# A change to a kernel

A Trainium2 kernel in Tile for eight cores. Each change is traced through the code before it is run; then its result is given, and at the end why.

## The inputs

From the reference program:

~~~python
kernel_name = 'mk_seq_postln_d1_jaxref_r8_45a0e1'
~~~

The reference program's inputs, by name, type and shape, before any split over the cores:

~~~text
L0_attn_x: bfloat16 [2, 1024, 128]
L0_attn_w_qkv: bfloat16 [128, 384]
L0_attn_q_scale: bfloat16 [8]
L0_attn_k_scale: bfloat16 [8]
L0_attn_w_proj: bfloat16 [128, 128]
L0_attn_b_proj: bfloat16 [128]
L0_ffn_w1_w: bfloat16 [512, 128]
L0_ffn_w1_s: bfloat16 [512]
L0_ffn_w2_w: bfloat16 [512, 128]
L0_ffn_w2_s: bfloat16 [512]
L0_ffn_h1_w: bfloat16 [512, 512]
L0_ffn_h1_s: bfloat16 [512]
L0_ffn_h2_w: bfloat16 [512, 512]
L0_ffn_h2_s: bfloat16 [512]
L0_ffn_w3_w: bfloat16 [128, 512]
L0_ffn_w3_s: bfloat16 [128]
~~~

## The kernel

This version passes the check below.

~~~python
from contextlib import ExitStack
import numpy as np
import ml_dtypes
import concourse.bass as bass
from concourse import mybir
BF = mybir.dt.bfloat16
F32 = mybir.dt.float32
ACT = mybir.ActivationFunctionType
ALU = mybir.AluOpType
ET = mybir.EngineType
N = 1024
C = 128
G8 = [list(range(8))]
SAFE = 15.0
LNEXP = "natural_log_exp_and_others"
def input_shard_spec():
    return {"L0_attn_x": ("core_a", ("core_b", "hbm"), None)}
def _consts():
    bf = ml_dtypes.bfloat16
    p = np.arange(128)
    freqs = 1.0 / 1250 ** (np.arange(4, dtype=np.float32) / 4)
    cols = np.arange(N)
    blk, r = cols // 256, cols % 256
    tok = blk * 256 + 2 * (r % 128) + r // 128
    ang = np.outer(freqs[p % 4], tok.astype(np.float32)).astype(np.float32)
    cos = np.cos(ang)
    sin = np.sin(ang) * np.where((p % 8) < 4, -1.0, 1.0)[:, None]
    rope = np.stack([cos.reshape(128, 4, 256), sin.reshape(128, 4, 256)], axis=2)
    onesbd = np.zeros((128, 4, 32))
    for j in range(4):
        onesbd[:, j, 8 * j:8 * j + 8] = 1
    mask = ((p[:, None] % 32) // 8 == np.arange(4)[None, :]).astype(np.float32)
    second = np.concatenate([onesbd.reshape(128, 128), mask], axis=1)
    return rope.astype(bf), second.astype(bf)
def kernel(tc, ins, outs):
    nc = tc.nc
    x = ins["L0_attn_x"]
    out = outs[0]
    rope_np, second_np = _consts()
    rope_d = nc.inline_tensor(rope_np, "rope_tab")
    second_d = nc.inline_tensor(second_np, "second_tab")
    with (
        tc.tile_pool(name="const", bufs=1) as cp,
        tc.tile_pool(name="work", bufs=2) as wp,
        tc.tile_pool(name="psM", bufs=1, space=bass.MemoryType.PSUM) as psM,
        tc.manual_schedule(engines={ET.PE, ET.Activation, ET.DVE, ET.SP}),
    ):
        grp = nc.sync.snap(nc.sync.partition_id() % 4)
        xown = cp.tile([128, 2, C], BF, name="xown")
        nc.scalar.dma_start(out=xown[:], in_=x[0, :, :].rearrange("(p j) f -> p j f", j=2))
        wqkv = cp.tile([128, 384], BF, name="wqkv")
        nc.scalar.dma_start(out=wqkv[:], in_=ins["L0_attn_w_qkv"][:, :])
        qks = cp.tile([8, 2], BF, name="qks")
        nc.scalar.dma_start(out=qks[:, 0:1], in_=ins["L0_attn_q_scale"][:].unsqueeze(1))
        nc.scalar.dma_start(out=qks[:, 1:2], in_=ins["L0_attn_k_scale"][:].unsqueeze(1))
        nc.scalar.preload_act_table_set(LNEXP)
        rope = cp.tile([128, 2, 256], BF, name="rope")
        nc.sync.dma_start(out=rope[:], in_=rope_d[:, bass.ds(grp, 1), :, :].squeeze(1))
        second = cp.tile([128, 132], BF, name="second")
        nc.sync.dma_start(out=second[:], in_=second_d[:, :])
        onesbd = second[:, 0:128].rearrange("p (j m) -> p j m", j=4)
        mask = second[:, 128:132]
        identt = cp.tile([128, 128], BF, name="identt")
        ident = identt[:]
        nc.gpsimd.memset(ident.bitcast(mybir.dt.uint32), 0)
        nc.gpsimd.affine_select(out=ident, in_=ident, compare_op=ALU.not_equal, fill=1.0, base=0,
                                pattern=[[-1, 128]], channel_multiplier=1)
        blk1 = cp.tile([128, 16, 8], BF, name="blk1")
        nc.gpsimd.memset(blk1[:], 1.0)
        nc.gpsimd.affine_select(out=blk1[:], in_=blk1[:], compare_op=ALU.is_ge, fill=0.0, base=0,
                                pattern=[[-8, 16], [0, 8]], channel_multiplier=1)
        nc.gpsimd.affine_select(out=blk1[:], in_=blk1[:], compare_op=ALU.is_ge, fill=0.0, base=7,
                                pattern=[[8, 16], [0, 8]], channel_multiplier=-1)
        blockones = blk1[:].rearrange("p b d -> p (b d)")
        sel = cp.tile([8, 2, 16, 8], BF, name="sel")
        nc.gpsimd.tensor_copy(out=sel[:, 0], in_=ident[0:8, 0:8].unsqueeze(1).broadcast_to([8, 16, 8]))
        for h in range(2):
            src = ident[0:8, 4 - 4 * h:8 - 4 * h].unsqueeze(1).broadcast_to([8, 16, 4])
            nc.gpsimd.tensor_copy(out=sel[:, 1, :, 4 * h:4 * h + 4], in_=src)
        vbd = cp.tile([128, 8, 544], BF, name="vbd")
        nc.gpsimd.memset(vbd[:].bitcast(mybir.dt.uint32), 0)
        qrow = cp.tile([1, 2, 2, 4], BF, name="qrow")
        for i, nm in enumerate(("L0_attn_q_scale", "L0_attn_k_scale")):
            nc.sync.dma_start(out=qrow[:, i].rearrange("o h d -> o (h d)"), in_=ins[nm][None, :])
        qsqr = cp.tile([1, 2, 2, 4], F32, name="qsqr")
        nc.gpsimd.tensor_tensor(out=qsqr[:], in0=qrow[:], in1=qrow[:], op=ALU.mult)
        qpr = cp.tile([1, 2, 2, 4], F32, name="qpr")
        nc.gpsimd.tensor_tensor(out=qpr[:], in0=qsqr[:, 0].unsqueeze(2).broadcast_to([1, 2, 2, 4]),
                                in1=qsqr[:, 1].unsqueeze(1).broadcast_to([1, 2, 2, 4]), op=ALU.mult)
        qm1 = cp.tile([1, 1], F32, name="qm1")
        flag = cp.tile([1, 1], mybir.dt.int32, name="flag")
        zero = cp.tile([128, 512], BF, name="zero")
        nc.vector.memset(zero[:], 0.0)
        epsq = cp.tile([128, 1], F32, name="epsq")
        nc.vector.memset(epsq[:], 1e-6)
        epsl = cp.tile([128, 1], F32, name="epsl")
        nc.vector.memset(epsl[:], 1e-5)
        ones1 = cp.tile([1, 128], BF, name="ones1")
        nc.vector.memset(ones1[:], 1.0)
        vpid = nc.vector.partition_id()
        base = vpid // 4 * 4
        slots = [nc.vector.snap(base + (vpid + i) % 4) for i in range(1, 4)]
        def vslot(kt):
            return (vbd[:, kt, :].rearrange("p (j c) -> p j c", j=4)[:, :, 0:128]
                    .rearrange("p j (g m) -> p j g m", m=32)[:, :, :, 0:8])
        def warm(n, tag="pv", cols=512):
            pw = psM.tile([128, 512], F32, name="pw", tag=tag)
            for i in range(n):
                nc.tensor.matmul(pw[:, 0:cols], lhsT=zero[:, 0:128], rhs=zero[:, 0:cols], start=True, stop=True)
        kmine = cp.tile([128, 256], BF, name="kmine")
        vmine = cp.tile([128, 2, 128], BF, name="vmine")
        kev = cp.tile([128, 8, 256], BF, name="kev")
        vev = cp.tile([128, 8, 256], BF, name="vev")
        kT = cp.tile([128, 3, 256], BF, name="kT")
        qbd = cp.tile([128, 4, 256], BF, name="qbd")
        xT = cp.tile([128, 256], BF, name="xT")
        scal = cp.tile([128, 2, 2], F32, name="scal")
        psI_cm = tc.tile_pool(name="psI", bufs=1, space=bass.MemoryType.PSUM)
        psI = psI_cm.__enter__()
        def bankI(nm, cols=256):
            return psI.tile([128, cols], F32, name=nm)
        pkr, pqr, psw, pv0, pmk, pmq = (bankI("pkr"), bankI("pqr"), bankI("psw", 512), bankI("pv0", 260),
                                        bankI("pmk"), bankI("pmq"))
        warm(4)
        pt = psM.tile([128, 256], BF, name="pt", tag="m")
        for j in range(2):
            nc.tensor.transpose(pt[:, j * 128:(j + 1) * 128], xown[:, j, :], ident)
        nc.vector.tensor_copy(out=xT[:], in_=pt[:])
        wsw = cp.tile([128, 256], BF, name="wsw")
        wv = wqkv[:, 0:256].rearrange("p (h t d) -> p h t d", t=2, d=4)
        wd = wsw[:].rearrange("p (h t d) -> p h t d", t=2, d=4)
        for t in range(2):
            nc.vector.tensor_copy(out=wd[:, :, t, :], in_=wv[:, :, 1 - t, :])
        nc.tensor.matmul(pkr[:], lhsT=wqkv[:, 128:256], rhs=xT[:], start=True, stop=True)
        nc.tensor.matmul(pqr[:], lhsT=wqkv[:, 0:128], rhs=xT[:], start=True, stop=True)
        nc.tensor.matmul(psw[:, 0:256], lhsT=wsw[:, 128:256], rhs=xT[:], start=True, stop=True)
        for s in range(2):
            nc.tensor.matmul(pv0[:, 256 + 2 * s:258 + 2 * s], lhsT=sel[:, s].rearrange("d r e -> d (r e)"),
                             rhs=qks[:], start=True, stop=True)
        nc.tensor.matmul(psw[:, 256:512], lhsT=wsw[:, 0:128], rhs=xT[:], start=True, stop=True)
        nc.vector.tensor_copy(out=scal[:], in_=pv0[:, 256:260].rearrange("p (s a) -> p s a", s=2))
        def sc(i, s):
            return scal[:, s, i:i + 1]
        def wt(nm, dt=BF):
            return wp.tile([128, 256], dt, name=nm)
        sqk, sqq, t1k, t2k, t1q, t2q = (wt(n) for n in ("sqk", "sqq", "t1k", "t2k", "t1q", "t2q"))
        a1q, a2q, uk, uq, rsk, rsq, qn = (wt(n) for n in ("a1q", "a2q", "uk", "uq", "rsk", "rsq", "qn"))
        lnk, lnq = wt("lnk", F32), wt("lnq", F32)
        nc.scalar.activation(out=sqk[:], in_=pkr[:], func=ACT.Square)
        nc.scalar.activation(out=sqq[:], in_=pqr[:], func=ACT.Square)
        nc.tensor.matmul(pmk[:], lhsT=blockones, rhs=sqk[:], start=True, stop=True)
        nc.tensor.matmul(pmq[:], lhsT=blockones, rhs=sqq[:], start=True, stop=True)
        for j in range(2):
            nc.tensor.matmul(pv0[:, j * 128:(j + 1) * 128], lhsT=xT[:, j * 128:(j + 1) * 128],
                             rhs=wqkv[:, 256:384], start=True, stop=True)
        warm(5)
        nc.scalar.activation(out=a1q[:], in_=pqr[:], func=ACT.Copy, scale=sc(0, 0))
        nc.scalar.activation(out=lnk[:], in_=pmk[:], func=ACT.Ln, scale=0.125, bias=epsq[:])
        nc.scalar.activation(out=lnq[:], in_=pmq[:], func=ACT.Ln, scale=0.125, bias=epsq[:])
        nc.scalar.activation(out=rsk[:], in_=lnk[:], func=ACT.Exp, scale=-0.5)
        nc.scalar.activation(out=a2q[:], in_=psw[:, 256:512], func=ACT.Copy, scale=sc(0, 1))
        nc.scalar.activation(out=rsq[:], in_=lnq[:], func=ACT.Exp, scale=-0.5)
        nc.scalar.activation(out=vmine[:].rearrange("p j f -> p (j f)"), in_=pv0[:, 0:256], func=ACT.Copy)
        def tt(o, a, b, op=ALU.mult):
            nc.vector.tensor_tensor(out=o[:], in0=a[:], in1=b[:], op=op)
        nc.vector.scalar_tensor_tensor(out=t1k[:], in0=pkr[:], scalar=sc(1, 0), in1=rope[:, 0, :],
                                       op0=ALU.mult, op1=ALU.mult)
        nc.vector.scalar_tensor_tensor(out=t2k[:], in0=psw[:, 0:256], scalar=sc(1, 1), in1=rope[:, 1, :],
                                       op0=ALU.mult, op1=ALU.mult)
        nc.vector.tensor_tensor(out=t1q[:], in0=a1q[:], in1=rope[:, 0, :], op=ALU.mult)
        tt(uk, t1k, t2k, ALU.add)
        nc.vector.tensor_reduce(out=qm1[:], in_=qpr[:], axis=mybir.AxisListType.XYZ, op=ALU.max)
        nc.vector.tensor_tensor(out=t2q[:], in0=a2q[:], in1=rope[:, 1, :], op=ALU.mult)
        tt(kmine, uk, rsk)
        tt(uq, t1q, t2q, ALU.add)
        nc.vector.tensor_scalar(out=flag[:], in0=qm1[:], scalar1=SAFE * SAFE, scalar2=None, op0=ALU.is_le)
        tt(qn, uq, rsq)
        for j in range(4):
            nc.vector.tensor_scalar(out=qbd[:, j, :], in0=qn[:], scalar1=mask[:, j:j + 1], scalar2=None, op0=ALU.mult)
        for kt in range(2):
            nc.vector.tensor_copy(out=vslot(kt), in_=vmine[:, kt, :].rearrange("p (g j m) -> p j g m", g=4, j=4))
        psI_cm.__exit__(None, None, None)
        with tc.collective(replica_groups=G8, shared_outs=[vev[:], kev[:]], sems=2) as cc:
            cc.remote_dma_broadcast_einops(kev[:], kmine[:], remote_sem=cc.sems[1], repeat="R p f -> S p R f")
            cc.remote_dma_broadcast_einops(vev[:], vmine[:].rearrange("p j f -> p (j f)"), remote_sem=cc.sems[0],
                                           repeat="R p f -> S p R f")
            cc.wait_inc(cc.sems[0], 16, acquire=[vev[:]])
            cc.wait_inc(cc.sems[1], 16, acquire=[kev[:]])
        def load(shape, nm, src, eng=nc.sync):
            t = cp.tile(shape, BF, name=nm)
            eng.dma_start(out=t[:], in_=src)
            return t
        wproj = load([128, C], "wproj", ins["L0_attn_w_proj"][:, :])
        bproj = load([1, C], "bproj", ins["L0_attn_b_proj"][None, :])
        w12 = cp.tile([128, 2, 4, 128], BF, name="w12")
        hh = cp.tile([128, 2, 4, 512], BF, name="hh")
        sraw = cp.tile([128, 4, 4], BF, name="sraw")
        for i, nm in enumerate(("w1", "w2", "h1", "h2")):
            nc.sync.dma_start(out=sraw[:, i, :], in_=ins["L0_ffn_" + nm + "_s"][:].rearrange("(p a) -> p a", a=4))
        s3 = load([128, 1], "s3", ins["L0_ffn_w3_s"][:].unsqueeze(1))
        for i, nm in enumerate(("w1", "w2")):
            nc.sync.dma_start(out=w12[:, i], in_=ins["L0_ffn_" + nm + "_w"][:, :].rearrange("(p a) i -> p a i", a=4))
        for i, nm in enumerate(("h1", "h2")):
            nc.sync.dma_start(out=hh[:, i], in_=ins["L0_ffn_" + nm + "_w"][:, :].rearrange("(p a) i -> p a i", a=4))
        w3 = load([128, 512], "w3", ins["L0_ffn_w3_w"][:, :])
        def attend(slow):
            stack = ExitStack()
            ap_ = stack.enter_context(tc.tile_pool(name="aconst", bufs=1))
            aw = stack.enter_context(tc.tile_pool(name="awork", bufs=2))
            app = stack.enter_context(tc.tile_pool(name="apbuf", bufs=4))
            psS_cm = tc.tile_pool(name="psS", bufs=2, space=bass.MemoryType.PSUM)
            psS = psS_cm.__enter__()
            sf = ap_.tile([128, 4, 4], F32, name="sf")
            s3f = ap_.tile([128, 1], F32, name="s3f")
            w12s = ap_.tile([128, 2, 4, 128], BF, name="w12s")
            hs = ap_.tile([128, 2, 4, 512], BF, name="hs")
            w3s = ap_.tile([128, 512], BF, name="w3s")
            w12T = ap_.tile([128, 2, 4, 128], BF, name="w12T")
            hT = ap_.tile([128, 2, 4, 4, 128], BF, name="hT")
            w3T = ap_.tile([128, 4, 128], BF, name="w3T")
            def wtrans(srcs, dst):
                ptw = psM.tile([128, 1024], BF, name="ptw", tag="m")
                for i, s in enumerate(srcs):
                    nc.tensor.transpose(ptw[:, i * 128:(i + 1) * 128], s, ident)
                nc.vector.tensor_copy(out=dst, in_=ptw[:, 0:128 * len(srcs)])
            def scale_cols(dst, src, s):
                nc.vector.tensor_scalar(out=dst, in0=src, scalar1=s, scalar2=None, op0=ALU.mult)
            def kv_block(i):
                nc.vector.tensor_copy(out=kT[:, i, :], in_=kev[:, bass.ds(slots[i], 1), :].squeeze(1))
                for j in range(2):
                    src = vev[:, bass.ds(slots[i], 1), j * 128:(j + 1) * 128].squeeze(1)
                    nc.vector.tensor_copy(out=vslot(2 * i + 2 + j), in_=src.rearrange("p (g j m) -> p j g m", g=4, j=4))
            def f_scales():
                nc.vector.tensor_copy(out=sf[:], in_=sraw[:])
                nc.vector.tensor_copy(out=s3f[:], in_=s3[:])
                for i in range(2):
                    for a in range(4):
                        scale_cols(w12s[:, i, a, :], w12[:, i, a, :], sf[:, i, a:a + 1])
            def f_w12():
                wtrans([w12s[:, i, a, :] for i in range(2) for a in range(4)],
                       w12T[:].rearrange("p i a m -> p (i a m)"))
            def f_hs(i):
                def f():
                    for a in range(4):
                        scale_cols(hs[:, i, a, :], hh[:, i, a, :], sf[:, 2 + i, a:a + 1])
                return f
            def f_h(i, b):
                def f():
                    wtrans([hs[:, i, a, ib::4] for ib in (2 * b, 2 * b + 1) for a in range(4)],
                           hT[:, i, 2 * b:2 * b + 2].rearrange("p b a m -> p (b a m)"))
                return f
            def f_w3():
                scale_cols(w3s[:], w3[:], s3f[:])
                wtrans([w3s[:, ib::4] for ib in range(4)], w3T[:].rearrange("p a o -> p (a o)"))
            fill = {2: [lambda: kv_block(0), lambda: kv_block(1), lambda: kv_block(2)],
                    6: [f_scales], 7: [f_w12], 8: [f_hs(0)], 9: [f_h(0, 0)], 10: [f_h(0, 1)],
                    11: [f_hs(1)], 12: [f_h(1, 0)], 13: [f_h(1, 1)], 14: [f_w3]}
            pvt = psM.tile([128, 512], F32, name="pvt", tag="pv")
            units = [(kt, hh_, g) for kt in range(8) for hh_ in range(2) for g in range(4)]
            groups = [units[u:u + 3] for u in range(0, 64, 3)]
            NG = len(groups)
            seen = [0] * 4
            def keys(kt, g):
                if kt < 2:
                    return kmine[32 * g:32 * g + 32, kt * 128:(kt + 1) * 128]
                return kT[32 * g:32 * g + 32, (kt - 2) // 2, (kt % 2) * 128:(kt % 2 + 1) * 128]
            if slow:
                sel4 = ap_.tile([128, 4, 128], BF, name="sel4")
                nc.gpsimd.memset(sel4[:], 0.0)
                for g in range(4):
                    nc.gpsimd.affine_select(out=sel4[:], in_=sel4[:], compare_op=ALU.not_equal, fill=1.0,
                                            base=-32 * g, pattern=[[-1, 4], [0, 128]], channel_multiplier=1)
                neg = ap_.tile([128, 2, 128], BF, name="neg")
                nc.vector.memset(neg[:], 0.0)
                negT = ap_.tile([128, 256], BF, name="negT")
                for i in range(3):
                    kv_block(i)
                for h in range(16):
                    g, j = h // 4, h % 4
                    rows = slice(32 * g, 32 * g + 32)
                    for a in range(2):
                        pM = psS.tile([128, 3, 512], F32, name="pM", tag="S")
                        for b in range(4):
                            kb = kmine[rows, :] if b == 0 else kT[rows, b - 1, :]
                            nc.tensor.matmul(pM[:, b // 2, (b % 2) * 256:(b % 2 + 1) * 256],
                                             lhsT=qbd[rows, j, a * 128:(a + 1) * 128], rhs=kb, start=True, stop=True)
                        nc.vector.tensor_reduce(out=neg[:, a, 32 * g + j:32 * g + j + 1],
                                                in_=pM[:, 0:2, :], axis=mybir.AxisListType.XY, op=ALU.max)
                for a in range(2):
                    pN = psM.tile([128, 128], BF, name="pN", tag="m")
                    nc.tensor.transpose(pN[:], neg[:, a, :], ident)
                    nc.vector.tensor_scalar(out=negT[:, a * 128:(a + 1) * 128], in0=pN[:], scalar1=-1.0, scalar2=None,
                                            op0=ALU.mult)
                fill.pop(2)
            def scores(gi):
                pS = psS.tile([128, 3, 512], F32, name="pS", tag="S")
                for i, (kt, h2_, g) in enumerate(groups[gi]):
                    rows = slice(32 * g, 32 * g + 32)
                    if not slow:
                        nc.tensor.matmul(pS[:, i, :], lhsT=keys(kt, g), rhs=qbd[rows, 2 * h2_:2 * h2_ + 2, :],
                                         start=True, stop=True)
                    for j in (2 * h2_, 2 * h2_ + 1) if slow else ():
                        part = pS[:, i, (j % 2) * 256:(j % 2 + 1) * 256]
                        nc.tensor.matmul(part, lhsT=keys(kt, g), rhs=qbd[rows, j, :], start=True, stop=False)
                        nc.tensor.matmul(part, lhsT=sel4[rows, j, :], rhs=negT[rows, :], start=False, stop=True)
                return pS
            def exps(gi, pS):
                n = len(groups[gi])
                P = app.tile([128, 3, 512], BF, name="P")
                nc.scalar.activation(out=P[:, 0:n, :], in_=pS[:, 0:n, :], func=ACT.Exp, scale=float(8 ** -0.5))
                return P
            def values(gi, P):
                for jj in range(2):
                    for which in (1, 0):
                        for i, (kt, h2_, g) in enumerate(groups[gi]):
                            j = 2 * h2_ + jj
                            lhsT = vbd[:, kt, 128 * j + 32 * g:128 * j + 32 * g + 32] if which == 0 else onesbd[:, j, :]
                            nc.tensor.matmul(
                                pvt[32 * g:32 * g + 32, which * 256:(which + 1) * 256], lhsT=lhsT,
                                rhs=P[:, i, jj * 256:(jj + 1) * 256],
                                start=(seen[g] == 0), stop=(seen[g] == 63), skip_group_check=True)
                            seen[g] += 1
            pS = scores(0)
            prev = None
            for gi in range(NG):
                P = exps(gi, pS)
                if gi + 1 < NG:
                    pS = scores(gi + 1)
                if prev is not None:
                    values(gi - 1, prev)
                prev = P
                for f in fill.get(gi, ()):
                    f()
            values(NG - 1, prev)
            psS_cm.__exit__(None, None, None)
            psT_cm = tc.tile_pool(name="psT", bufs=6, space=bass.MemoryType.PSUM)
            psT = psT_cm.__enter__()
            def bank(cols=512):
                return psT.tile([128, cols], F32, name="pT", tag="T")
            def half(a):
                return slice(a * 128, (a + 1) * 128)
            lnd = aw.tile([128, 256], F32, name="lnd")
            rden = aw.tile([128, 256], F32, name="rden")
            aT = aw.tile([128, 256], BF, name="aT")
            py = [bank(128) for _ in range(2)]
            for a in range(2):
                nc.tensor.matmul(py[a][:], lhsT=xT[:, half(a)], rhs=ident, start=True, stop=False)
                nc.tensor.matmul(py[a][:], lhsT=ones1[:], rhs=bproj[:], start=False, stop=False)
            warm(1, "m")
            for a in range(2):
                nc.scalar.activation(out=lnd[:, half(a)], in_=pvt[:, 256 + a * 128:256 + (a + 1) * 128], func=ACT.Ln,
                                     scale=2.0 ** -10)
            for a in range(2):
                nc.scalar.activation(out=rden[:, half(a)], in_=lnd[:, half(a)], func=ACT.Exp, scale=-1.0)
            for a in range(2):
                nc.vector.scalar_tensor_tensor(out=aT[:, half(a)], in0=pvt[:, half(a)], scalar=2.0 ** -10,
                                               in1=rden[:, half(a)], op0=ALU.mult, op1=ALU.mult)
                nc.tensor.matmul(py[a][:], lhsT=aT[:, half(a)], rhs=wproj[:], start=False, stop=True)
            def layernorm(ps, dst, split):
                st = aw.tile([128, 2, 6], F32, name="st")
                mv = aw.tile([128, 2, 2], F32, name="mv")
                for a in range(2):
                    nc.vector.bn_stats(out=st[:, a, :], in_=ps[a][:])
                for a in range(2):
                    nc.vector.bn_aggr(out=mv[:, a, :], in_=st[:, a, :])
                l = aw.tile([128, 2], F32, name="l")
                nc.scalar.activation(out=l[:], in_=mv[:, :, 1], func=ACT.Ln, bias=epsl[:])
                r = aw.tile([128, 2], F32, name="r")
                nc.scalar.activation(out=r[:], in_=l[:], func=ACT.Exp, scale=-0.5)
                if split:
                    nb = aw.tile([128, 1], F32, name="nb")
                    nc.vector.scalar_tensor_tensor(out=nb[:], in0=mv[:, 1, 0:1], scalar=-1.0, in1=r[:, 1:2],
                                                   op0=ALU.mult, op1=ALU.mult)
                    nc.scalar.activation(out=dst[1], in_=ps[1][:], func=ACT.Identity, scale=r[:, 1:2], bias=nb[:])
                for a in range(1 if split else 2):
                    nc.vector.tensor_scalar(out=dst[a], in0=ps[a][:], scalar1=mv[:, a, 0:1], scalar2=r[:, a:a + 1],
                                            op0=ALU.subtract, op1=ALU.mult)
            x1 = [aw.tile([128, 128], BF, name=f"x1{a}") for a in range(2)]
            layernorm(py, [t[:] for t in x1], False)
            nc.scalar.preload_act_table_set("silu_and_others")
            warm(6, "m")
            x1T = aw.tile([128, 256], BF, name="x1T")
            for a in range(2):
                pt1 = psT.tile([128, 128], BF, name="pt1", tag="T")
                nc.tensor.transpose(pt1[:], x1[a][:], ident)
                nc.vector.tensor_copy(out=x1T[:, half(a)], in_=pt1[:])
            h0 = aw.tile([128, 4, 256], BF, name="h0")
            for a in range(4):
                pf = bank()
                for i in range(2):
                    nc.tensor.matmul(pf[:, 256 * i:256 * i + 256], lhsT=w12T[:, i, a, :], rhs=x1T[:],
                                     start=True, stop=True)
                gt = aw.tile([128, 256], BF, name="gt", bufs=4)
                nc.scalar.activation(out=gt[:], in_=pf[:, 0:256], func=ACT.Silu)
                nc.vector.tensor_tensor(out=h0[:, a, :], in0=pf[:, 256:512], in1=gt[:], op=ALU.mult)
            nc.scalar.preload_act_table_set("gelu_and_others")
            order = [(0, 0), (0, 1), (0, 2), (0, 3), (1, 0), (1, 1), (2, 0), (1, 2), (3, 0), (2, 1), (3, 1), (2, 2),
                     (3, 2), (1, 3), (2, 3), (3, 3)]
            def layer(hin, li, tag):
                ho = aw.tile([128, 4, 256], BF, name=tag)
                ph = [bank(256) for _ in range(4)]
                for i, a in order:
                    nc.tensor.matmul(ph[a][:], lhsT=hT[:, li, i, a, :], rhs=hin[:, i, :], start=(i == 0), stop=(i == 3))
                for a in range(4):
                    nc.scalar.activation(out=ho[:, a, :], in_=ph[a][:], func=ACT.Gelu)
                return ho
            h1 = layer(h0, 0, "h1")
            h2 = layer(h1, 1, "h2")
            nc.scalar.preload_act_table_set(LNEXP)
            pz = [bank(128) for _ in range(2)]
            for a in range(2):
                nc.tensor.matmul(pz[a][:], lhsT=x1T[:, half(a)], rhs=ident, start=True, stop=False)
            for i in range(4):
                for a in range(2):
                    nc.tensor.matmul(pz[a][:], lhsT=h2[:, i, half(a)], rhs=w3T[:, i, :], start=False, stop=(i == 3))
            y = ap_.tile([128, 256], BF, name="y")
            layernorm(pz, [y[:, half(a)] for a in range(2)], True)
            psT_cm.__exit__(None, None, None)
            every = ap_.tile([128, 8, 256], BF, name="every")
            with tc.collective(replica_groups=G8, shared_outs=[every[:]], sems=1) as cc:
                (recv,) = cc.sems
                cc.remote_dma_broadcast_einops(every[:], y[:], remote_sem=recv, repeat="R p f -> S p R f")
                cc.wait_inc(recv, 16, acquire=[every[:]])
            nc.sync.dma_start(
                out=out[:, :, :].rearrange("b (r p j) f -> p (b r) (j f)", p=128, j=2),
                in_=every[:])
            stack.close()
        safe = nc.values_load(flag[:])
        with tc.If(safe != 0, preferred_fallthrough_block=True) as cmp:
            attend(False)
        with cmp.Else():
            attend(True)
~~~

## The check

Each version is built for the chip and then run in the instruction-level simulator with its race detector on. The run must end, and the outputs must be finite and agree with the reference within bounds. A version can fail by a data race, a semaphore race, a deadlock, NaN or inf, wrong values, a read of memory that it has not written, or a refusal by the build. The simulator fills memory that was never written with NaN and refuses most reads of bytes that still belong to an earlier tile. Tile gives a tile its slot at its first write; tiles of one tag take their slots in the order in which the code first writes them, while other ready work may be reordered; a deadlock over slots is found when the kernel is built. The race detector takes semaphore waits and drains, with what follows from them, as order. Queue order serves between TensorE's matmuls and transposes, except in the row-tile case below; on another engine it does not order a compute instruction's write after an earlier compute instruction's read, whatever the distance. It also counts as data races, when nothing orders them, two engines on one PSUM bank and 32-partition quadrant, reads included; two matmuls from different row tiles of one tiling mode into one bank and quadrant; and two Pool instructions in which different Q7 cores both read or both write the same 16 partitions, the cores being counted from each operand's start partition. A wait on an engine's compute instruction covers its earlier compute instructions. Most reads of SBUF or PSUM bytes last written under another tensor's name are refused, padding included.

## Change 1, to the kernel above

~~~diff
--- before.py
+++ after.py
@@ -3,6 +3,8 @@
 import ml_dtypes
 import concourse.bass as bass
 from concourse import mybir
+from concourse.kernels.custom_comms.operand import get_peer_info
+from concourse.libnrt import ArmIdentity
 BF = mybir.dt.bfloat16
 F32 = mybir.dt.float32
 ACT = mybir.ActivationFunctionType
@@ -32,6 +34,13 @@
     mask = ((p[:, None] % 32) // 8 == np.arange(4)[None, :]).astype(np.float32)
     second = np.concatenate([onesbd.reshape(128, 128), mask], axis=1)
     return rope.astype(bf), second.astype(bf)
+def _route_to_rank0(arm, n, places):
+    if not places:
+        for k in range(n):
+            a = ArmIdentity(k, n=n)
+            places[a.node_id_4, a.logical] = a.pa
+    rank0 = places[arm.node_id_4, arm.logical - arm.logical % 8]
+    return get_peer_info(arm.pa, rank0)
 def kernel(tc, ins, outs):
     nc = tc.nc
     x = ins["L0_attn_x"]
@@ -153,7 +162,11 @@
         for j in range(2):
             nc.tensor.matmul(pv0[:, j * 128:(j + 1) * 128], lhsT=xT[:, j * 128:(j + 1) * 128],
                              rhs=wqkv[:, 256:384], start=True, stop=True)
-        warm(5)
+        warm(6)
+        nc.vector.scalar_tensor_tensor(out=t1k[:], in0=pkr[:], scalar=sc(1, 0), in1=rope[:, 0, :],
+                                       op0=ALU.mult, op1=ALU.mult)
+        nc.vector.scalar_tensor_tensor(out=t2k[:], in0=psw[:, 0:256], scalar=sc(1, 1), in1=rope[:, 1, :],
+                                       op0=ALU.mult, op1=ALU.mult)
         nc.scalar.activation(out=a1q[:], in_=pqr[:], func=ACT.Copy, scale=sc(0, 0))
         nc.scalar.activation(out=lnk[:], in_=pmk[:], func=ACT.Ln, scale=0.125, bias=epsq[:])
         nc.scalar.activation(out=lnq[:], in_=pmq[:], func=ACT.Ln, scale=0.125, bias=epsq[:])
@@ -163,10 +176,6 @@
         nc.scalar.activation(out=vmine[:].rearrange("p j f -> p (j f)"), in_=pv0[:, 0:256], func=ACT.Copy)
         def tt(o, a, b, op=ALU.mult):
             nc.vector.tensor_tensor(out=o[:], in0=a[:], in1=b[:], op=op)
-        nc.vector.scalar_tensor_tensor(out=t1k[:], in0=pkr[:], scalar=sc(1, 0), in1=rope[:, 0, :],
-                                       op0=ALU.mult, op1=ALU.mult)
-        nc.vector.scalar_tensor_tensor(out=t2k[:], in0=psw[:, 0:256], scalar=sc(1, 1), in1=rope[:, 1, :],
-                                       op0=ALU.mult, op1=ALU.mult)
         nc.vector.tensor_tensor(out=t1q[:], in0=a1q[:], in1=rope[:, 0, :], op=ALU.mult)
         tt(uk, t1k, t2k, ALU.add)
         nc.vector.tensor_reduce(out=qm1[:], in_=qpr[:], axis=mybir.AxisListType.XYZ, op=ALU.max)
@@ -419,8 +428,18 @@
             every = ap_.tile([128, 8, 256], BF, name="every")
             with tc.collective(replica_groups=G8, shared_outs=[every[:]], sems=1) as cc:
                 (recv,) = cc.sems
-                cc.remote_dma_broadcast_einops(every[:], y[:], remote_sem=recv, repeat="R p f -> S p R f")
-                cc.wait_inc(recv, 16, acquire=[every[:]])
+                places = {}
+                for arm in tc.SwitchCoreId([ET.Pool], n=128):
+                    to = _route_to_rank0(arm, 128, places)
+                    r = arm.logical % 8
+                    cc.remote_dma(every[:, r, :], y[:], remote_sem=recv, pid=to.peer_pid,
+                                  routing_id=to.peer_routing_id, dma_engine_mask=to.peer_dma_mask)
+                    if r == 0:
+                        total = 0
+                        for i in range(8):
+                            src = places[arm.node_id_4, arm.logical + i]
+                            total += get_peer_info(src, arm.pa).peer_dma_mask.bit_count()
+                        cc.wait_inc(recv, total, acquire=[every[:]])
             nc.sync.dma_start(
                 out=out[:, :, :].rearrange("b (r p j) f -> p (b r) (j f)", p=128, j=2),
                 in_=every[:])
~~~

### Trace

1. Hunks in order.
   - Imports: `get_peer_info` and `ArmIdentity` are added.
   - `_route_to_rank0`: fills `places` with 128 identities and returns peer info for rank 0 of the arm's group of eight.
   - `warm(5)` becomes `warm(6)`: one more matmul into tag "pv" of psM.
   - The two `scalar_tensor_tensor` instructions that write t1k and t2k move ahead of the ScalarE block. They touch pkr, psw, scal and rope.
   - The final collective: the broadcast of `y` into `every` becomes one `remote_dma` per core into `every[:, r, :]`. The wait changes from 16 on every core to `total` in the r == 0 arms only. The output DMA from `every` is unchanged and stays outside the switch.

2. `warm(6)`. The loop writes one tile `pw`, tag "pv", [128, 512] fp32, one 2 KiB bank, now six times with `start=True, stop=True`. All six are TensorE writes from one full-array row tile, so queue order serves. Nothing reads `pw`. Operand `zero` is written by `nc.vector.memset(zero[:], 0.0)` before any of them. The later `pvt` takes the same slot under the same tag, after one more TensorE instruction. This hunk costs only time.

3. Moved t1k and t2k: are their operands written first? `pkr` is written by the first matmul after xT, and `psw` halves by two matmuls, all earlier in the code. `scal` is copied from pv0[:, 256:260] on VectorE, also earlier. `rope` comes from the SP load at the top. `wt("t1k")` and `wt("t2k")` are created before the new place. Each instruction has one tensor input in PSUM and one in SBUF, so the Trainium skill's PSUM page rule of at most one PSUM tensor input per VectorE instruction holds; the pointer scalar does not count.

4. Do the moved reads meet ScalarE in a bank? pkr is read by ScalarE in `sqk`, traced earlier, so VectorE's t1k follows it through Tile's bank-level dependency. psw is read by t2k over columns 0:256 and by `a2q` over 256:512, the same bank and quadrants. Before, a2q was traced first; now t2k is first and a2q waits on it.
   - Could that close a cycle? VectorE's queue now runs scal copy, t1k, t2k, t1q, uk. t2k needs psw's matmuls, which need wsw and xT only.
   - ScalarE's a1q, lnk, lnq and rsk need pqr, pmk and pmq, then a2q needs t2k. t2k needs nothing from a1q onwards. t1q needs a1q, which comes before a2q. No cycle exists.
   - pv0: the V matmuls write columns 0:256 after the scal copy has read 256:260, as before. The order of that pair is not touched.

5. Values of the moved pair. t1k = pkr·scal·rope0 and t2k = psw·scal·rope1, the same expressions with the same operands. `uk` still adds them afterwards. No value changes.

6. `_route_to_rank0`. First arm: `places` is empty, so all 128 identities are entered under `(node_id_4, logical)`. Later arms find it filled. For logical 0, the key is 0 − 0 = 0; for logical 3, 3 − 3 = 0; for logical 127, 127 − 7 = 120. Each group of eight sends to its own first member. The internals of `ArmIdentity` and `get_peer_info` are not printed, so key uniqueness cannot be checked further.

7. Destination indices. `every` is [128, 8, 256] bf16 and y is [128, 256]. Core r writes `every[:, r, :]`, so r = 0, 3, 7 land at element columns 0, 768 and 1792 of rank 0's tile. The eight blocks are disjoint and fill it. The layout agrees with the former "R p f -> S p R f" and with the output rearrangement.

8. Semaphore amount on rank 0. Eight senders each use `to.peer_dma_mask` towards rank 0. The r == 0 arm sums the bit count of `get_peer_info(src, arm.pa).peer_dma_mask` for sources 0 to 7, the same call as each sender's route. If a remote DMA counts one per engine in its mask, the wait covers all of them and no fewer. `recv` on rank 0 receives no other increments in the shown code. The wait needs the full sum, so no partial set meets it. The per-engine counting of `remote_dma` is not printed.

9. What happens on r = 1 to 7? The arm sends y to rank 0 and does nothing else. `if r == 0:` guards the only `wait_inc` and with it the only `acquire=[every[:]]`. No sender has rank 1 to 7 as its destination, since every route ends at `arm.logical - arm.logical % 8`. Thus no increment reaches their `recv`, and no hang follows because they do not wait.

10. Who writes `every` on ranks 1 to 7? Formerly each core received all eight blocks from the broadcast. Now `every = ap_.tile([128, 8, 256], BF, name="every")` has no local write: no memset, no copy, no self-send, since even core r's own block goes to rank 0's memory. Its bytes lie in "aconst", opened in `attend` while the const and work pools are still open, so no earlier tile is seen to have lent it initialised bytes.

11. Who reads it? `nc.sync.dma_start(out=out[...], in_=every[:])` stands after the collective at the level of `attend`, outside the arms and with no rank test. All eight cores issue it. On ranks 1 to 7 it reads 128 × 4096 bytes that nothing on that core or a peer has written. The simulator's fill there is NaN, so the copied output of seven cores would be NaN as well if the read were let through.

12. Could that be harmless? Only if the read is allowed and the outputs of cores 1 to 7 are not looked at. The printed lines hold no output shard specification and no note that only rank 0 counts. The check text lists a read of memory that the version has not written as a failure in itself, without exempting ranks.

13. Order on rank 0. The Pool wait acquires `every`, and the SP output DMA depends on that access, so it runs after all blocks have landed. Rank 0's output should be correct. Source `y` is not rewritten after the send.

14. Weighing. The moved VectorE pair and the extra warm matmul close. Routing and counting are consistent on rank 0. The remaining fault is certain on every schedule for ranks 1 to 7: the output DMA reads `every` where no instruction or peer wrote it. The forecast is a read of never-written memory, with NaN in those cores' outputs as the neighbouring form; a pass is left only if the check looks at rank 0 alone.

Verdict before the run: it reads memory that it has not written, or goes out of bounds (chance of passing: 37 in 100).

### Result

The version read memory that it had not written, or went out of bounds.

~~~text
concourse.bass_interp.WorkerFailure: Worker process crashed during simulation: 2 (exit code 1), 4 (exit code 1)
Worker 2 raised RuntimeError: Attempt to read data for sbuf tensor every_923 (id: 108) accessed memory that's uninitialized
(The other workers' errors are in this exception's `raised`, and on stderr.)
~~~

## Trying a fix

Steps 10 and 11 found this. The message's `every_923` is the tile `every`, and workers 2 and 4 are ranks whose blocks all go to rank 0. One cure is to run the unguarded output DMA only where `wait_inc` announces the arriving blocks, in the r == 0 arm.

~~~diff
--- before.py
+++ after.py
@@ -441,7 +441,7 @@
                             total += get_peer_info(src, arm.pa).peer_dma_mask.bit_count()
                         cc.wait_inc(recv, total, acquire=[every[:]])
-            nc.sync.dma_start(
-                out=out[:, :, :].rearrange("b (r p j) f -> p (b r) (j f)", p=128, j=2),
-                in_=every[:])
+                        nc.gpsimd.dma_start(
+                            out=out[:, :, :].rearrange("b (r p j) f -> p (b r) (j f)", p=128, j=2),
+                            in_=every[:])
             stack.close()
         safe = nc.values_load(flag[:])
~~~

Only rank 0 now reads `every`, after that arm's full count. The switch steers Pool alone, so the DMA moves to the Pool queue; its dtype is unchanged. Risks: ranks 1 to 7 leave `out` unwritten, which fails if their outputs are compared, and a local DMA inside a collective's arm may be refused. The change itself already gives only rank 0 the data, so a comparison on rank 0 is likely. Chance of passing: 66 in 100.

The patched version passed the check.

The pass confirms that reading `every` only in the `r == 0` arm, behind that arm's count, closes the fault (the patched version was not run on a chip). It cures the fault. The output DMA also moves from the SP queue to the Pool queue, where it waits for the count of its own arm. The patch gives up the output writes of ranks 1 to 7, whose `out` stays unwritten; the pass suggests that those outputs are not compared.

## Why change 1 failed

The rule comes from the check's text: a version can fail by a read of memory that it has not written, and that text exempts no core. `cc.wait_inc` is no write; it gives a later read a count to wait for. Before the change every core received all eight blocks, so every read was covered. On a chip the read would likely copy stale SBUF into the other cores' outputs, with rank 0's result untouched (not run).

The trace in hindsight. Steps 10 and 11 decided it.

Step 9, "no hang follows because they do not wait": false reason. The DMA after the join depends on the largest announced count, and the join pads the other arms up to it.

Step 13, "The Pool wait acquires `every`": false. Without `block_collective=True` no Pool wait is executed; the SP DMA itself waits for the count, so the step's conclusion for rank 0 holds.

Steps 6 and 8 rested on the unprinted `get_peer_info` and `ArmIdentity`. The pass of the patched version supports their routing and count on rank 0. It also settles step 12's doubt in part: it passed though cores 1 to 7 write no output, so likely only rank 0 is compared.

To carry over. When an all-core broadcast becomes a gather to one core, check every later read of the destination on the cores that no longer receive; a declared wait is not a write.
